# A change to a kernel

A Trainium2 kernel in raw Bass. Each change is traced through the code before it is run; then its result is given, and at the end why.

## The inputs

From the reference program:

~~~python
kernel_name = 'mk_prb_d1_jaxref_r4_49d362'
~~~

The reference program's inputs, by name, type and shape:

~~~text
L0_attn_x: float32 [4, 512, 512]
L0_attn_Win: float32 [2048, 512]
L0_attn_Wconv: float32 [1024, 1, 4]
L0_attn_bconv: float32 [1024]
L0_attn_Wx: float32 [160, 1024]
L0_attn_Wdt: float32 [1024, 128]
L0_attn_bdt: float32 [1024]
L0_attn_Wout: float32 [512, 1024]
L0_attn_A_log: float32 [1024, 16]
L0_attn_D: float32 [1024]
L0_ffn_w_gating: float32 [2, 512, 2048]
L0_ffn_w_linear: float32 [2048, 512]
~~~

## The kernel

This version passes the check below. Parts that the changes do not touch are left out, as marked.

~~~python
from contextlib import ExitStack
import concourse.bass as bass
from concourse import mybir
F32 = mybir.dt.float32
F32R = mybir.dt.float32r
BF16 = mybir.dt.bfloat16
FP8 = mybir.dt.float8e4
U8 = mybir.dt.uint8
ALU = mybir.AluOpType
ACT = mybir.ActivationFunctionType
P = 128
B, L, H = 4, 512, 512
DI, N, TAPS, R = 1024, 16, 4, 128
HID = 2048
T = B * L
HT = H // P
LT = L // P
KU = DI // P
EPS = 1e-5
FP8_MAX = 240.0
Z_CAP = 30.0
C_TAP, C_BCONV, C_BDT, C_D, NCOL = 0, 4, 5, 6, 7
CHUNK = 2048
CHUNKS = (2 * H // P * HID + HID // P * H) // CHUNK
CHUNKS_PER_B = CHUNKS // B
NS = 2
G = N // NS
G_AHEAD = 6
SLOTS = 4
WINS = 4
DTS = 4
EARLY = 5
PRODS = 8
M = N - 1
PROD0_ADDED = 8
HIDS = (3, 3, 3, 3, 4)
FFN_UNITS, MOST = len(HIDS), max(HIDS)
GATE = {4: 8, 5: 0, 6: 8, 7: 4}
OUT_A = {4: 12, 5: 10, 6: 0, 7: 0}
OUT_A_ADDED = {(5, 6): 0, (6, 5): 1, (6, 9): 2, (7, 9): 3}
LIN = {4: (), 5: ((0, 6),), 6: ((1, 4), (2, 12)), 7: ((3, 8),)}
LIN_MADE = {h: k for k in LIN for h, _ in LIN[k]}
LIN_COPIED = {(5, 15): 0, (6, 12): 1, (7, 6): 2, (7, 15): 3}
def build(nc, x, xT, win_hs, win_gate, wdt, wx, cols, alog, wffn, wout, outT):
    dram = [nc.dram_tensor(name, shape, dt, kind="Internal").ap() for name, shape, dt in (
        ("xnT_d", [B, P, HT * L], F32), ("xn8_d", [B, P, HT * L], U8), ("unit_d", [B * KU, P, 3 * L], F32),
        ("bc_d", [B, 2 * N, L], F32), ("w8_d", [CHUNKS, P, CHUNK], U8))]
    with ExitStack() as both:
        ident = both.enter_context(nc.sbuf_tensor("ident", [P, P], F32))
        neg_a = both.enter_context(nc.sbuf_tensor("neg_a", [P, KU, N], F32))
        b_all = [both.enter_context(nc.sbuf_tensor(f"b_all{g}", [P, NS, L], F32)) for g in range(G_AHEAD)]
        b_loaded = [both.enter_context(nc.semaphore(f"b_loaded{g}")) for g in range(G)]
        block_a(nc, x, win_hs, wx, wdt, cols, alog, wffn, ident, neg_a, b_all, b_loaded, dram)
        block_b(nc, xT, win_gate, wout, outT, ident, neg_a, b_all, b_loaded, dram)
def block_a(nc, x, win_hs, wx, wdt, cols, alog, wffn, ident, neg_a, b_all, b_loaded, dram):
    xnT_d, xn8_d, unit_d, bc_d, w8_d = dram
    with ExitStack() as ctx:
        def sb(name, shape, dt=F32):
            return ctx.enter_context(nc.sbuf_tensor(name, shape, dt))
        def ps(name, shape):
            return ctx.enter_context(nc.psum_tensor(name, shape, F32))
        def sem(name):
            return ctx.enter_context(nc.semaphore(name))
        x_rest = sb("x_rest", [P, (B - 1) * LT, H])
        stats = sb("stats", [P, LT, 6])
        moments = sb("moments", [P, LT, 2])
        vare, sd, rstd, newton = (sb(n, [P, LT]) for n in ("vare", "sd", "rstd", "newton"))
        xn = sb("xn", [P, LT, H])
        xnT = sb("xnT", [P, HT, L])
        xnT_hi = sb("xnT_hi", [P, HT, L], F32R)
        xnT_lo = sb("xnT_lo", [P, HT, L], F32R)
        xn8 = sb("xn8", [P, HT, L], U8)
        cols_sb = sb("cols_sb", [P, KU, NCOL])
        win_sb = sb("win_sb", [P, WINS, HT * P])
        win_hi = sb("win_hi", [P, KU, HT * P], F32R)
        win_lo = sb("win_lo", [P, KU, HT * P], F32R)
        wx_hi = sb("wx_hi", [P, KU, R + 2 * N], F32R)
        wx_lo = sb("wx_lo", [P, KU, R + 2 * N], F32R)
        wdt_sb = sb("wdt_sb", [P, DI])
        conv = sb("conv", [P, 2, L])
        hs = sb("hs", [P, KU, L])
        hs_hi = sb("hs_hi", [P, 2, L], F32R)
        hs_lo = sb("hs_lo", [P, 2, L], F32R)
        hsd = sb("hsd", [P, 2, L])
        dtin = sb("dtin", [P, L])
        bc = sb("bc", [2 * N, L])
        soft = sb("soft", [P, 3, L])
        dt_du = sb("dt_du", [P, DTS, 2, L])
        wf = sb("wf", [P, CHUNK])
        wx_sb = wf[:, 0:KU * (R + 2 * N)].rearrange("p (k r) -> p k r", k=KU)
        w8 = sb("w8", [P, CHUNK], U8)
        tp = [ps(f"tp{i}", [P, L]) for i in range(2)]
        proj = [ps(f"proj{i}", [P, L]) for i in range(3)]
        dt_ps = ps("dt_ps", [P, L])
        bc_ps = ps("bc_ps", [P, L])
        z_bank = [ps("z_ps", [P, L]), dt_ps, bc_ps]
        ident_zero, ident_ready = sem("ident_zero"), sem("ident_ready")
        const_loaded, wdt_loaded = sem("const_loaded"), sem("wdt_loaded")
        alog_loaded, neg_a_ready = sem("alog_loaded"), sem("neg_a_ready")
        x_loaded, x_rest_loaded = sem("x_loaded"), sem("x_rest_loaded")
        var_ready, sd_ready = sem("var_ready"), sem("sd_ready")
        xn_ready, xn_used = sem("xn_ready"), sem("xn_used")
        tp_ready, xnT_ready, xnT_stored = sem("tp_ready"), sem("xnT_ready"), sem("xnT_stored")
        xn8_stored = sem("xn8_stored")
        wf_loaded, w8_ready, w8_stored = sem("wf_loaded"), sem("w8_ready"), sem("w8_stored")
        win_loaded, win_split = [sem(f"win_loaded{i}") for i in range(WINS)], sem("win_split")
        win_hi_ready, wx_hi_ready, wx_split = sem("win_hi_ready"), sem("wx_hi_ready"), sem("wx_split")
        lo_ready = sem("lo_ready")
        hs_hi_ready, hs_lo_ready, ssm_summed = sem("hs_hi_ready"), sem("hs_lo_ready"), sem("ssm_summed")
        proj_ready, tap_ready, conv_ready, hs_ready = sem("proj_ready"), sem("tap_ready"), sem("conv_ready"), sem("hs_ready")
        hsd_ready, hsd_stored = sem("hsd_ready"), [sem(f"hsd_stored{i}") for i in range(2)]
        ssm_copied, bc_stored = sem("ssm_copied"), sem("bc_stored")
# ... lines 113 to 118 left out
        def row(tensor, n):
            return tensor[bass.ds(n, 1), :, :].rearrange("o p n -> p (o n)")
        def run_batches(eng, body):
            with eng.Fori(0, B - 1) as b:
                body(b, False)
            body(B - 1, True)
        @block.sync
        def _(sp):
            def wait(semaphore, value):
                sp.wait_ge(semaphore, value)
                sp.sem_inc(waited, 1)
            def load_x(b):
                tiles = x_rest[:, (b - 1) * LT:b * LT, :] if b else xn[:, :, :]
                sp.dma_start(tiles, x[b * L:(b + 1) * L, :].rearrange("(t p) h -> p t h", p=P)
                             ).then_inc(x_rest_loaded if b else x_loaded, 16)
            def load_chunk(c):
                sp.dma_start(wf[:, :], row(wffn, c)).then_inc(wf_loaded, 16)
# ... lines 136 to 152 left out
                def chunk(i):
                    c = b * CHUNKS_PER_B + i
                    wait(w8_ready, c + 1)
                    sp.dma_start(row(w8_d, c), w8[:, :]).then_inc(w8_stored, 16)
                    if not (last and i == CHUNKS_PER_B - 1):
                        load_chunk(c + 1)
# ... lines 159 to 184 left out
            for stored in dt_du_stored:
                wait(stored, 16 * B * (KU // DTS) + 16)
        @block.gpsimd
        def _(pool):
            nc.gpsimd.memset(ident[:, :], 0.0).then_inc(ident_zero, 1)
            pool.wait_ge(ident_zero, 1)
            nc.gpsimd.affine_select(out=ident[:, :], in_=ident[:, :], compare_op=ALU.not_equal, fill=1.0,
                                    base=0, pattern=[[-1, P]], channel_multiplier=1).then_inc(ident_ready, 1)
            for k in range(KU):
                pool.wait_ge(win_hi_ready, k + 1)
                nc.gpsimd.tensor_tensor(win_lo[:, k, :], win_sb[:, k % WINS, :], win_hi[:, k, :], ALU.subtract).then_inc(win_split, 1)
                if k == WINS:
                    pool.wait_ge(wx_hi_ready, 1)
                    nc.gpsimd.tensor_tensor(wx_lo[:, :, :], wx_sb, wx_hi[:, :, :], ALU.subtract).then_inc(wx_split, 1)
            def body(b, last):
                for k in range(KU):
                    pool.wait_ge(hs_hi_ready, b * KU + k + 1)
                    pool.wait_ge(ssm_summed, b * KU + k + 1)
                    nc.gpsimd.tensor_tensor(hs_lo[:, k % 2, :], hs[:, k, :], hs_hi[:, k % 2, :], ALU.subtract).then_inc(hs_lo_ready, 1)
                for k in range(KU):
                    pool.wait_ge(dt_ready, b * KU + k + 1 + KU)
                    nc.gpsimd.tensor_tensor(dt_du[:, k % DTS, 1, :], dt_du[:, k % DTS, 0, :], hs[:, k, :], ALU.mult).then_inc(du_ready, 1)
            run_batches(pool, body)
        @block.vector
        def _(dve):
            LN_LINKS, CONV_LINKS = 7, TAPS - 2
            links = [0]
            def link(ins):
                links[0] += 1
                ins.then_inc(dve_done, 1)
                dve.wait_ge(dve_done, links[0])
            def statistics(x_tile):
                for t in range(LT):
                    ins = nc.vector.bn_stats(out=stats[:, t, :], in_=x_tile(t))
                link(ins)
                dve.sem_inc(waited, 1)
                for t in range(LT):
                    ins = nc.vector.bn_aggr(out=moments[:, t, :], in_=stats[:, t, :])
                link(ins)
                nc.vector.tensor_scalar(vare[:, :], moments[:, :, 1], EPS, None, ALU.add).then_inc(var_ready, 1)
            def normalise(b, x_tile):
                dve.wait_ge(sd_ready, b + 1)
                link(nc.vector.reciprocal(rstd[:, :], sd[:, :]))
                link(nc.vector.tensor_tensor(newton[:, :], rstd[:, :], rstd[:, :], ALU.mult))
                link(nc.vector.tensor_tensor(newton[:, :], newton[:, :], vare[:, :], ALU.mult))
                link(nc.vector.tensor_scalar(newton[:, :], newton[:, :], -0.5, 1.5, ALU.mult, ALU.add))
                link(nc.vector.tensor_tensor(rstd[:, :], rstd[:, :], newton[:, :], ALU.mult))
                for t in range(LT):
                    ins = nc.vector.tensor_scalar(xn[:, t, :], x_tile(t), moments[:, t, 0:1], rstd[:, t:t + 1],
                                                  ALU.subtract, ALU.mult)
                ins.then_inc(xn_ready, 1)
            def low_tiles(b, first, last):
                for h in range(first, last):
                    dve.wait_ge(xnT_ready, b * HT + h + 1 + 2)
                    nc.vector.tensor_tensor(xnT_lo[:, h, :], xnT[:, h, :], xnT_hi[:, h, :], ALU.subtract).then_inc(lo_ready, 1)
            dve.sem_inc(dt_ready, KU)
            dve.wait_ge(x_loaded, 16)
            statistics(lambda t: xn[:, t, :])
            normalise(0, lambda t: xn[:, t, :])
            for k in range(KU):
                if k == WINS:
                    low_tiles(0, 0, HT)
                dve.wait_ge(win_loaded[k % WINS], 16 * (k // WINS) + 16)
                nc.vector.tensor_copy(win_hi[:, k, :], win_sb[:, k % WINS, :]).then_inc(win_hi_ready, 1)
            dve.wait_ge(const_loaded, 32)
            def convolve(b, k):
                dve.wait_ge(tap_ready, b * KU + k + 1)
                for back in range(1, TAPS):
                    ins = nc.vector.scalar_tensor_tensor(
                        out=conv[:, k % 2, back:L], in0=proj[k % 3][:, 0:L - back],
                        scalar=cols_sb[:, k, C_TAP + TAPS - 1 - back:C_TAP + TAPS - back],
                        in1=conv[:, k % 2, back:L], op0=ALU.mult, op1=ALU.add)
                    if back < TAPS - 1:
                        link(ins)
                ins.then_inc(conv_ready, 1)
            convolve(0, 0)
            dve.wait_ge(neg_a_ready, 1)
            nc.vector.tensor_scalar(neg_a[:, :, :], neg_a[:, :, :], -1.0, None, ALU.mult).then_inc(neg_a_ready, 1)
            dve.wait_ge(x_rest_loaded, 16 * (B - 1))
            def body(b, last):
                def next_tile(t):
                    return x_rest[:, bass.ds(b * LT + t, 1), :].rearrange("p o h -> p (o h)")
                links[0] = b * (LN_LINKS + KU * CONV_LINKS) + LN_LINKS + CONV_LINKS
                for k in range(KU):
# ... lines 269 to 275 left out
                    if k in (1, 4, 7):
# ... lines 277 to 279 left out
                        dve.sem_inc(waited, 1)
                        nc.vector.tensor_scalar(w8[:, :].bitcast(FP8), wf[:, :], FP8_MAX, -FP8_MAX,
                                                ALU.min, ALU.max, saturate=False).then_inc(w8_ready, 1)
                if not last:
                    low_tiles(b + 1, 0, HT - 1)
                def capped(k):
                    dve.wait_ge(dt_mm, b * KU + k + 1)
                    if k >= 3:
                        dve.wait_ge(dt_ready, b * KU + k - 2 + KU)
                    nc.vector.tensor_scalar(soft[:, k % 3, :], z_bank[k % 3][:, :], cols_sb[:, k, C_BDT:C_BDT + 1], Z_CAP,
                                            ALU.add, ALU.min).then_inc(z_ready, 1)
                capped(0)
# ... lines 292 to 294 left out
                for k in range(KU):
                    dve.wait_ge(soft_ready, b * KU + k + 1)
                    dve.wait_ge(dt_du_stored[k % DTS], b * (16 * KU // DTS) + 16 * (k // DTS) + 16)
                    nc.vector.scalar_tensor_tensor(
                        out=dt_du[:, k % DTS, 0, :], in0=z_bank[k % 3][:, :], scalar=cols_sb[:, k, C_BDT:C_BDT + 1],
                        in1=soft[:, k % 3, :], op0=ALU.add, op1=ALU.max).then_inc(dt_ready, 1)
# ... lines 301 to 306 left out
        def _(act):
            def copy_tiles(b, first, last):
                for h in range(first, last):
                    act.wait_ge(tp_ready, b * HT + h + 1)
                    if h == 0:
                        act.wait_ge(xnT_stored, b * 16 + 16)
                        act.wait_ge(xn8_stored, b * 16 + 16)
                    nc.scalar.activation(xnT_hi[:, h, :], tp[h % 2][:, :], ACT.Copy)
                    nc.scalar.activation(xn8[:, h, :].bitcast(FP8), tp[h % 2][:, :], ACT.Copy, saturate=False)
                    nc.scalar.activation(xnT[:, h, :], tp[h % 2][:, :], ACT.Copy).then_inc(xnT_ready, 1)
            def deviation(b):
                act.wait_ge(var_ready, b + 1)
                nc.scalar.activation(sd[:, :], vare[:, :], ACT.Sqrt).then_inc(sd_ready, 1)
# ... lines 320 to 327 left out
            def newest_tap(b, k):
                act.wait_ge(proj_ready, b * KU + k + 1)
                if k >= 2:
                    act.wait_ge(hs_ready, b * KU + k - 1)
                nc.scalar.activation(conv[:, k % 2, :], proj[k % 3][:, :], ACT.Identity,
                                     bias=cols_sb[:, k, C_BCONV:C_BCONV + 1],
                                     scale=cols_sb[:, k, C_TAP + TAPS - 1:C_TAP + TAPS]).then_inc(tap_ready, 1)
# ... lines 335 to 338 left out
                def silu(k):
                    act.wait_ge(conv_ready, b * KU + k + 1)
                    act.wait_ge(du_ready, b * KU + k + 1)
                    if k == 0:
                        act.wait_ge(hsd_ready, b * KU + 1)
                    nc.scalar.activation(hs[:, k, :], conv[:, k % 2, :], ACT.Silu).then_inc(hs_ready, 1)
                def high_part(k):
                    act.wait_ge(hs_ready, b * KU + k + 1)
                    act.wait_ge(ssm_summed, b * KU + k + 1)
                    nc.scalar.activation(hs_hi[:, k % 2, :], hs[:, k, :], ACT.Copy).then_inc(hs_hi_ready, 1)
                def skip_term(k):
                    act.wait_ge(hs_ready, b * KU + k + 1)
                    act.wait_ge(hsd_stored[k % 2], b * (16 * KU // 2) + 16 * (k // 2) + 16)
                    nc.scalar.activation(hsd[:, k % 2, :], hs[:, k, :], ACT.Copy,
                                         scale=cols_sb[:, k, C_D:C_D + 1]).then_inc(hsd_ready, 1)
# ... lines 354 to 385 left out
        def _(pe):
            def transposes(b, first, last):
                for h in range(first, last):
                    if h == 0:
                        pe.wait_ge(xn_ready, b + 1)
                    pe.wait_ge(xnT_ready, b * HT + h + 1)
                    for t in range(LT):
                        ins = nc.tensor.transpose(tp[h % 2][:, t * P:(t + 1) * P], xn[:, t, h * P:(h + 1) * P], ident[:, :])
                    ins.then_inc(tp_ready, 1)
            def products(bank, hi, lo, high, low, start, stop):
                nc.tensor.matmul(bank, hi, low, start=start, stop=False)
                nc.tensor.matmul(bank, lo, high, start=False, stop=False)
                return nc.tensor.matmul(bank, hi, high, start=False, stop=stop)
# ... lines 399 to 422 left out
                def ssm_inputs(k):
                    pe.wait_ge(hs_lo_ready, b * KU + k + 1)
                    if k == 0:
                        pe.wait_ge(dt_ready, b * KU + KU)
                    high, low = hs_hi[:, k % 2, :], hs_lo[:, k % 2, :]
                    products(dt_ps[:, :], wx_hi[:, k, 0:R], wx_lo[:, k, 0:R], high, low, k == 0, k == KU - 1)
                    products(bc_ps[0:2 * N, :], wx_hi[:, k, R:], wx_lo[:, k, R:], high, low, k == 0, k == KU - 1
                             ).then_inc(ssm_summed, 1)
                def project_dt(k):
                    if k >= 3:
                        pe.wait_ge(dt_ready, b * KU + k - 2 + KU)
                    nc.tensor.matmul(z_bank[k % 3][:, :], wdt_sb[:, k * P:(k + 1) * P], dtin[:, :],
                                     start=True, stop=True).then_inc(dt_mm, 1)
                for k in range(2, KU):
                    project(b, k)
                    if k >= 3:
                        ssm_inputs(k - 3)
                if not last:
                    transposes(b + 1, 0, 2)
                ssm_inputs(KU - 3)
                ssm_inputs(KU - 2)
                if not last:
                    transposes(b + 1, 2, 3)
                ssm_inputs(KU - 1)
                if not last:
                    transposes(b + 1, 3, 4)
                pe.wait_ge(ssm_copied, b + 1)
                for k in range(KU):
                    project_dt(k)
                    if k in (2, 5) and not last:
                        project(b + 1, k // 3)
            run_batches(pe, body)
def pe_pieces(k):
    pieces = [[] for _ in range(1 + N)]
    def group(after, name, h=0):
        for c in range(4):
            pieces[1 + after + c].append((name, h, c))
    if k < FFN_UNITS:
        for i in range(2 * HIDS[k]):
            pieces[i].append(("ffn", i, 0))
    if k < HT:
        ends = k == HT - 1
        group(8 if ends else 6, "gate")
        group(4 if ends else 10, "out_b", k)
    else:
        group(GATE[k], "gate")
        for h, after in LIN[k]:
            group(after, "lin", h)
        group(OUT_A[k], "out_a", k - HT)
    return pieces
def bank_plan():
    order = []
    for k in range(KU):
        for n, pieces in enumerate(pe_pieces(k)):
            if n == 1:
                order.append((k, "back", 0))
            order += [(k, name, h) for name, h, c in pieces if c == 0]
    plan = {}
    for n, group in enumerate(order):
        twice = [(g, True, i) for i, g in enumerate(order)] + [(g, False, i) for i, g in enumerate(order[:n])]
        plan[group] = (n % 3, [(g, wrapped) for g, wrapped, i in reversed(twice) if i % 3 == n % 3][:3])
    return plan
def block_b(nc, xT, win_gate, wout, outT, ident, neg_a, b_all, b_loaded, dram):
    xnT_d, xn8_d, unit_d, bc_d, w8_d = dram
    plan = bank_plan()
    with ExitStack() as ctx:
        def sb(name, shape, dt=F32):
            return ctx.enter_context(nc.sbuf_tensor(name, shape, dt))
        def ps(name, shape):
            return ctx.enter_context(nc.psum_tensor(name, shape, F32))
        def sem(name):
            return ctx.enter_context(nc.semaphore(name))
        b_all = b_all + [sb(f"b_all{g}", [P, NS, L]) for g in range(G_AHEAD, G)]
        c_all = [sb(f"c_all{g}", [P, NS, L]) for g in range(G)]
        unit = sb("unit", [P, 2, 3, L])
        wgate = sb("wgate", [P, 2, HT * P])
        xnT = sb("xnT_b", [P, HT, L])
        xn8 = sb("xn8_b", [P, HT, L], U8)
        wout_sb = sb("wout_sb", [P, KU, H])
        wlin = sb("wlin", [P, HID // P, H], U8)
        wffn = sb("wffn", [P, 2, MOST, HT, 2, P], U8)
        y2 = sb("y2", [P, KU, L])
        sg = sb("sg", [P, L])
        dbu = sb("dbu", [P, SLOTS, L])
        early = sb("early", [P, EARLY, L])
        prod = sb("prod", [P, PRODS, L])
        prod0 = sb("prod0", [P, L])
        gate_bf = sb("gate_bf", [P, MOST, L], BF16)
        up_bf = sb("up_bf", [P, MOST, L], BF16)
        act8 = sb("act8", [P, HID // P, L], U8)
        ffn_bf = sb("ffn_bf", [P, HT, L], BF16)
        ident_bf = sb("ident_bf", [P, P], BF16)
        acc = sb("acc", [P, HT, L])
        y_t = sb("y_t", [P, L])
        da = [ps(f"da{i}", [P, L]) for i in range(SLOTS)]
        yT = ps("yT", [P, L])
        mm = [ps(f"mm{i}", [P, L]) for i in range(3)]
        const_loaded = sem("const_loaded_b")
        c_loaded = [sem(f"c_loaded{g}") for g in range(G)]
        unit_loaded = [sem(f"unit_loaded{i}") for i in range(2)]
        wgate_loaded = [sem(f"wgate_loaded{i}") for i in range(2)]
        wffn_loaded = [sem(f"wffn_loaded{i}") for i in range(2)]
        xnT_loaded, xn8_loaded = sem("xnT_loaded"), sem("xn8_loaded")
        acc_loaded = [sem(f"acc_loaded{h}") for h in range(HT)]
        out_stored = [sem(f"out_stored{h}") for h in range(HT)]
        da_ready, dbu_ready, scanned = sem("da_ready"), sem("dbu_ready"), sem("scanned")
        prod_ready, prod_used = sem("prod_ready"), sem("prod_used")
        prod0_ready, prod0_used = sem("prod0_ready"), sem("prod0_used")
        ident_bf_ready = sem("ident_bf_ready")
        y_t_ready, back_mm, y2_ready = sem("y_t_ready"), sem("back_mm"), sem("y2_ready")
        gate_mm, sg_ready = sem("gate_mm"), sem("sg_ready")
        ffn_mm, ffn_copied, gelu_ready = sem("ffn_mm"), sem("ffn_copied"), sem("gelu_ready")
        act_bf_ready, act8_ready = sem("act_bf_ready"), sem("act8_ready")
        lin_mm, lin_copied = sem("lin_mm"), sem("lin_copied")
        out_a_mm, out_a_added = sem("out_a_mm"), sem("out_a_added")
        out_b_mm, out_b_added = sem("out_b_mm"), sem("out_b_added")
        waited = sem("waited_b")
        block = ctx.enter_context(nc.Block())
        def ffn_groups(b, k):
            return b * (2 * HID // P) + 2 * sum(HIDS[:k])
        def wffn_loads(b, k):
            return b * (16 * sum(HIDS[k % 2::2])) + 16 * sum(HIDS[k % 2:k + 1:2])
        def bank_read(b, k, name, at):
            if name == "ffn":
                return ffn_copied, ffn_groups(b, k) + at + 1
            if name == "gate":
                return sg_ready, b * KU + k + 1
            if name == "back":
                return y2_ready, b * KU + k
            if name == "out_b":
                return out_b_added, b * HT + k + 1
            return {"lin": lin_copied, "out_a": out_a_added}[name], b * HT + at + 1
        def unit_loads(b, k):
            return b * (16 * KU // 2) + 16 * (k // 2) + 16
        def run_units(eng, body):
            for k in range(HT):
                body(0, k, True)
            with eng.Fori(0, B - 1) as b:
                for k in range(HT, KU):
                    body(b, k, False)
                for k in range(HT):
                    body(b + 1, k, False)
            for k in range(HT, KU):
                body(B - 1, k, False)
        def row(tensor, n):
            return tensor[bass.ds(n, 1), :, :].rearrange("o p n -> p (o n)")
        @block.sync
        def _(sp):
            def wait(semaphore, value):
                sp.wait_ge(semaphore, value)
                sp.sem_inc(waited, 1)
            def load_unit(u, slot):
                sp.dma_start(unit[:, slot, :, :].rearrange("p w l -> p (w l)"), row(unit_d, u)).then_inc(unit_loaded[slot], 16)
            def load_wgate(k):
                sp.dma_start(wgate[:, k % 2, :], win_gate[k]).then_inc(wgate_loaded[k % 2], 16)
            def load_states(b, g, all_, first, loaded):
                src = bc_d[bass.ds(b, 1), first + g * NS:first + (g + 1) * NS, :].rearrange("o n l -> o (n l)")
                sp.dma_start(all_[g][:, :, :].rearrange("p n l -> p (n l)"),
                             src.broadcast_to([P, NS * L])).then_inc(loaded[g], 16)
            def load_wffn(k):
                for j in range(HIDS[k]):
                    tile = sum(HIDS[:k]) + j
                    sp.dma_start(wffn[:, k % 2, j, :, :, :].rearrange("p h s c -> p (h s c)"),
                                 w8_d[tile // 2, :, tile % 2 * (CHUNK // 2):(tile % 2 + 1) * (CHUNK // 2)]).then_inc(wffn_loaded[k % 2], 16)
            def load_xnT(b):
                sp.dma_start(xnT[:, :, :].rearrange("p k l -> p (k l)"), row(xnT_d, b)).then_inc(xnT_loaded, 16)
            def load_xn8(b):
                sp.dma_start(xn8[:, :, :].rearrange("p k l -> p (k l)"), row(xn8_d, b)).then_inc(xn8_loaded, 16)
            def load_acc(b, h):
                sp.dma_start(acc[:, h, :], xT[h * P:(h + 1) * P, bass.ds(b * L, L)]).then_inc(acc_loaded[h], 16)
            def store_out(b, h):
                wait(out_b_added, b * HT + h + 1 + HT)
                sp.dma_start(outT[h * P:(h + 1) * P, bass.ds(b * L, L)], acc[:, h, :]).then_inc(out_stored[h], 16)
            load_unit(0, 0)
            load_states(0, 0, c_all, N, c_loaded)
            load_xn8(0)
            load_wffn(0)
            for g in range(1, G):
                if g >= G_AHEAD:
                    load_states(0, g, b_all, 0, b_loaded)
                load_states(0, g, c_all, N, c_loaded)
                if g == 4:
                    load_wgate(0)
                    load_xnT(0)
            load_unit(1, 1)
            load_wgate(1)
            load_wffn(1)
            sp.dma_start(wlin[:, :, :].rearrange("p (c k) h -> p c (k h)", c=4),
                         w8_d[HID // P // 2:CHUNKS, :, :].rearrange("c p n -> p c n")).then_inc(const_loaded, 16)
            sp.dma_start(wout_sb[:, :, :], wout).then_inc(const_loaded, 16)
            for h in range(HT):
                load_acc(0, h)
            def loads(b, k, opening):
                u = b * KU + k
                last_batch = isinstance(b, int) and not opening
                if not (opening and k == 0) and not (last_batch and k == KU - 1):
                    wait(da_ready, u * N)
                    wait(dbu_ready, u * N)
                    wait(prod_used, u * M - M + PRODS)
                    load_unit(u + 1, (k + 1) % 2)
                    wait(gate_mm, u)
                    load_wgate((k + 1) % KU)
                if k < FFN_UNITS - 1 and not (opening and k == 0):
                    wait(ffn_mm, ffn_groups(b, k))
                    load_wffn(k + 1)
                if k == FFN_UNITS and not last_batch:
                    wait(ffn_mm, ffn_groups(b, k))
                    load_wffn(0)
                    load_xn8(b + 1)
                if k == KU - 1 and not last_batch:
                    for g in range(G):
                        wait(dbu_ready, u * N + (g + 1) * NS)
                        load_states(b + 1, g, b_all, 0, b_loaded)
                        wait(prod_ready, u * M + (g + 1) * NS - 1)
                        if g == 0:
                            wait(prod0_ready, u + 1)
                        load_states(b + 1, g, c_all, N, c_loaded)
                        if g == 4:
                            wait(gate_mm, u + 1)
                            load_xnT(b + 1)
            def outs(b, k):
                store_out(b - 1, k)
                wait(out_stored[k], b * 16)
                load_acc(b, k)
            for k in range(HT):
                loads(0, k, True)
            with sp.Fori(0, B - 1) as b:
                for k in range(HT, KU):
                    loads(b, k, False)
                for k in range(HT):
                    loads(b + 1, k, False)
                    if k >= 1:
                        outs(b + 1, k - 1)
                outs(b + 1, HT - 1)
            for k in range(HT, KU):
                loads(B - 1, k, False)
            for h in range(HT):
                store_out(B - 1, h)
            for h in range(HT):
                wait(out_stored[h], 16 * B)
        @block.scalar
        def _(act):
            def sum_of(u):
                act.wait_ge(prod_used, u * M + M + PRODS - 1)
                nc.scalar.activation(y_t[:, :], yT[:, :], ACT.Copy).then_inc(y_t_ready, 1)
            def body(b, k, opening):
                u = b * KU + k
                before = (k - 1) % KU
                first = opening and k == 0
                for n in range(N):
                    if n == EARLY and not first:
                        act.wait_ge(gate_mm, u)
                        if not (opening and k == 1):
                            act.wait_ge(y2_ready, u - 1)
                        nc.scalar.activation(sg[:, :], mm[plan[(before, "gate", 0)][0]][:, :], ACT.Silu).then_inc(sg_ready, 1)
                        if before < FFN_UNITS:
                            act.wait_ge(ffn_copied, ffn_groups(b, k))
                            tiles = gate_bf[:, 0:HIDS[before], :]
                            nc.scalar.activation(tiles, tiles, ACT.Gelu_apprx_tanh).then_inc(gelu_ready, 1)
                        nc.scalar.preload_act_table_set("natural_log_exp_and_others")
                        sum_of(u - 1)
                    if n == 0:
                        act.wait_ge(unit_loaded[k % 2], unit_loads(b, k))
                    if n >= EARLY:
                        act.wait_ge(prod_ready, u * M + n - SLOTS)
                    elif not first:
                        act.wait_ge(scanned, u * N - N + n + 1)
                    nc.scalar.activation(da[n % SLOTS][:, :] if n >= EARLY else early[:, n, :], unit[:, k % 2, 0, :], ACT.Exp,
                                         scale=neg_a[:, k, n:n + 1]).then_inc(da_ready, 1)
                    if k < FFN_UNITS and 0 <= n - 6 < 2 * HIDS[k]:
                        j, s = divmod(n - 6, 2)
                        if j == 0 and s == 0 and not first:
                            act.wait_ge(act8_ready, b * FFN_UNITS + k)
                        act.wait_ge(ffn_mm, ffn_groups(b, k) + n - 6 + 1)
                        nc.scalar.activation((gate_bf, up_bf)[s][:, j, :], mm[plan[(k, "ffn", n - 6)][0]][:, :],
                                             ACT.Copy).then_inc(ffn_copied, 1)
                    if (k, n) in LIN_COPIED:
                        h = LIN_COPIED[k, n]
                        act.wait_ge(lin_mm, b * HT + h + 1)
                        act.wait_ge(out_b_mm, b * HT)
                        nc.scalar.activation(ffn_bf[:, h, :], mm[plan[(LIN_MADE[h], "lin", h)][0]][:, :], ACT.Copy).then_inc(lin_copied, 1)
            nc.scalar.activation(ident_bf[:, :], ident[:, :], ACT.Copy).then_inc(ident_bf_ready, 1)
            nc.scalar.preload_act_table_set("natural_log_exp_and_others")
            run_units(act, body)
            act.wait_ge(gate_mm, B * KU)
            act.wait_ge(y2_ready, B * KU - 1)
            nc.scalar.activation(sg[:, :], mm[plan[(KU - 1, "gate", 0)][0]][:, :], ACT.Silu).then_inc(sg_ready, 1)
            sum_of(B * KU - 1)
        @block.gpsimd
        def _(pool):
            def body(b, k, opening):
                u = b * KU + k
                for n in range(N):
                    if n == 0:
                        pool.wait_ge(unit_loaded[k % 2], unit_loads(b, k))
                    if k == 0 and n % NS == 0:
                        pool.wait_ge(b_loaded[n // NS], b * 16 + 16)
                    if not (opening and k == 0 and n < SLOTS):
                        pool.wait_ge(scanned, u * N + n - SLOTS + 1)
                    nc.gpsimd.tensor_tensor(dbu[:, n % SLOTS, :], unit[:, k % 2, 1, :], b_all[n // NS][:, n % NS, :], ALU.mult).then_inc(dbu_ready, 1)
                    if n == SLOTS:
                        if opening and k == 0:
                            pool.wait_ge(scanned, 1)
                        if k == 0:
                            pool.wait_ge(c_loaded[0], b * 16 + 16)
                        nc.gpsimd.tensor_tensor(prod0[:, :], prod0[:, :], c_all[0][:, 0, :], ALU.mult).then_inc(prod0_ready, 1)
            run_units(pool, body)
        @block.vector
        def _(dve):
            def times_c(b, k, n):
                u = b * KU + k
                dve.wait_ge(scanned, u * N + n + 1)
                dve.wait_ge(prod_used, u * M + n)
                if k == 0 and (n == 1 or n % NS == 0):
                    dve.wait_ge(c_loaded[n // NS], b * 16 + 16)
                nc.vector.tensor_tensor(prod[:, n % PRODS, :], da[n % SLOTS][:, :], c_all[n // NS][:, n % NS, :], ALU.mult).then_inc(prod_ready, 1)
            def gated(u, k, bank):
                dve.wait_ge(back_mm, u + 1)
                dve.wait_ge(sg_ready, u + 1)
                nc.vector.tensor_tensor(y2[:, k, :], bank[:, :], sg[:, :], ALU.mult).then_inc(y2_ready, 1)
            def add_first_half(b, h):
                dve.wait_ge(acc_loaded[h], b * 16 + 16)
                dve.wait_ge(out_a_mm, b * HT + h + 1)
                nc.vector.tensor_tensor(acc[:, h, :], mm[plan[(HT + h, "out_a", h)][0]][:, :], acc[:, h, :],
                                        ALU.add).then_inc(out_a_added, 1)
            def add_second_half(b, h, bank):
                dve.wait_ge(out_b_mm, b * HT + h + 1)
                dve.wait_ge(out_a_added, b * HT + h + 1)
                nc.vector.tensor_tensor(acc[:, h, :], bank[:, :], acc[:, h, :], ALU.add).then_inc(out_b_added, 1)
            def body(b, k, opening):
                u = b * KU + k
                first = opening and k == 0
                for n in range(N):
                    dve.wait_ge(da_ready, u * N + n + 1)
                    dve.wait_ge(dbu_ready, u * N + n + 1)
                    if n == 0 and not first:
                        dve.wait_ge(prod0_used, u)
                    if 0 < n < SLOTS and not first:
                        dve.wait_ge(prod_ready, u * M + n - SLOTS + 1)
                    state = prod0 if n == 0 else da[n % SLOTS]
                    nc.vector.tensor_tensor_scan(state[:, :], early[:, n, :] if n < EARLY else state[:, :], dbu[:, n % SLOTS, :], 0.0,
                                                 ALU.mult, ALU.add).then_inc(scanned, 1)
                    if n > 1:
                        times_c(b, k, n - 1)
                    elif n == 0 and k > 0:
                        times_c(b, k - 1, N - 1)
                    elif n == 0 and not opening:
                        times_c(b - 1, KU - 1, N - 1)
                    if n == 3 and 1 <= k < HT and not opening:
                        add_second_half(b - 1, k - 1, mm[plan[(k - 1, "out_b", k - 1)][0]])
                    if n == 4 and 1 <= k <= FFN_UNITS:
                        tiles = gate_bf[:, 0:HIDS[k - 1], :]
                        dve.wait_ge(gelu_ready, b * FFN_UNITS + k)
                        nc.vector.tensor_tensor(tiles, tiles, up_bf[:, 0:HIDS[k - 1], :], ALU.mult).then_inc(act_bf_ready, 1)
                    if n == 5 and 1 <= k <= FFN_UNITS:
                        dve.wait_ge(act_bf_ready, b * FFN_UNITS + k)
                        dve.sem_inc(waited, 1)
                        nc.vector.tensor_scalar(act8[:, sum(HIDS[:k - 1]):sum(HIDS[:k]), :].bitcast(FP8), gate_bf[:, 0:HIDS[k - 1], :],
                                                FP8_MAX, -FP8_MAX, ALU.min, ALU.max, saturate=False).then_inc(act8_ready, 1)
                    if n == 6 and not first:
                        gated(u - 1, (k - 1) % KU, mm[plan[(k, "back", 0)][0]])
                    if (k, n) in OUT_A_ADDED:
                        add_first_half(b, OUT_A_ADDED[k, n])
                    if n == N - 1 and k == HT - 1 and not opening:
                        add_second_half(b - 1, k, mm[plan[(k, "out_b", k)][0]])
            run_units(dve, body)
            times_c(B - 1, KU - 1, N - 1)
            gated(B * KU - 1, KU - 1, mm[0])
            for h in range(HT):
                add_second_half(B - 1, h, mm[(h + 1) % 3])
        @block.tensor
        def _(pe):
            def back(u, bank):
                pe.wait_ge(y_t_ready, u + 1)
                for t in range(LT):
                    ins = nc.tensor.transpose(bank[:, t * P:(t + 1) * P], y_t[:, t * P:(t + 1) * P], ident[:, :])
                ins.then_inc(back_mm, 1)
            def project_out(bank, h, c, first):
                return nc.tensor.matmul(bank[:, :], wout_sb[:, c, h * P:(h + 1) * P], y2[:, c, :],
                                        start=(c == first), stop=(c == KU // 2 - 1))
            def add_ffn(bank, b, h):
                pe.wait_ge(lin_copied, b * HT + h + 1)
                return nc.tensor.matmul(bank[:, :], ident_bf[:, :], ffn_bf[:, h, :], start=False, stop=True)
            def take_bank(b, k, group, opening):
                bank, befores = plan[(k,) + group]
                for (kb, name, at), wrapped in befores:
                    if not (opening and (wrapped or name == "out_b" or (name == "back" and kb == 0))):
                        pe.wait_ge(*bank_read(b - 1 if wrapped else b, kb, name, at))
                        if name != "out_b":
                            break
                return mm[bank]
            group_bank = {}
            def beside(b, k, piece, opening):
                name, h, c = piece
                if name == "out_b" and opening:
                    return
                if name == "ffn":
                    j, s = divmod(h, 2)
                    if h == 0:
                        pe.wait_ge(wffn_loaded[k % 2], wffn_loads(b, k))
                        if k == 0:
                            pe.wait_ge(xn8_loaded, b * 16 + 16)
                    bank = take_bank(b, k, (name, h), opening)
                    pe.sem_inc(waited, 1)
                    for f in range(HT):
                        ins = nc.tensor.matmul(bank[:, :], wffn[:, k % 2, j, f, s, :].bitcast(FP8), xn8[:, f, :].bitcast(FP8),
                                               start=(f == 0), stop=(f == HT - 1))
                    ins.then_inc(ffn_mm, 1)
                    return
                if c == 0:
                    group_bank[name] = take_bank(b, k, (name, h), opening)
                bank = group_bank[name]
                if name == "gate":
                    if c == 0:
                        pe.wait_ge(wgate_loaded[k % 2], unit_loads(b, k))
                        if k == 0:
                            pe.wait_ge(xnT_loaded, b * 16 + 16)
                    ins = nc.tensor.matmul(bank[:, :], wgate[:, k % 2, c * P:(c + 1) * P], xnT[:, c, :],
                                           start=(c == 0), stop=(c == 3))
                    done = gate_mm
                elif name == "lin":
                    if c == 0:
                        pe.wait_ge(const_loaded, 32)
                        pe.wait_ge(act8_ready, b * FFN_UNITS + FFN_UNITS)
                        pe.sem_inc(waited, 1)
                    for i in range(4 * c, 4 * c + 4):
                        ins = nc.tensor.matmul(bank[:, :], wlin[:, i, h * P:(h + 1) * P].bitcast(FP8), act8[:, i, :].bitcast(FP8),
                                               start=(i == 0), stop=(i == HID // P - 1))
                    done = lin_mm
                elif name == "out_a":
                    if c == 0:
                        pe.wait_ge(const_loaded, 32)
                        pe.wait_ge(y2_ready, b * KU + KU // 2)
                    ins = project_out(bank, h, c, 0)
                    done = out_a_mm
                else:
                    if c == 0:
                        pe.wait_ge(y2_ready, b * KU)
# ... lines 861 to 866 left out
            def add_state(product, last):
                for t in range(LT):
                    ins = nc.tensor.matmul(yT[:, t * P:(t + 1) * P], product[:, t * P:(t + 1) * P], ident[:, :],
                                           start=False, stop=last, is_transpose=True, skip_group_check=True)
                return ins
            def body(b, k, opening):
                u = b * KU + k
                first = opening and k == 0
                before, *after = pe_pieces(k)
                for piece in before:
                    beside(b, k, piece, opening)
                pe.wait_ge(unit_loaded[k % 2], unit_loads(b, k))
                if not first:
                    pe.wait_ge(y_t_ready, u)
                for t in range(LT):
                    nc.tensor.matmul(yT[:, t * P:(t + 1) * P], unit[:, k % 2, 2, t * P:(t + 1) * P], ident[:, :],
                                     start=(t == 0), stop=False, is_transpose=True, skip_group_check=True)
                if not first:
                    back(u - 1, take_bank(b, k, ("back", 0), opening))
                for n, pieces in enumerate(after):
                    if n > 0:
                        pe.wait_ge(prod_ready, u * M + n)
                        add_state(prod[:, n % PRODS, :], n == N - 1).then_inc(prod_used, 1)
                    if n == PROD0_ADDED:
                        pe.wait_ge(prod0_ready, u + 1)
                        add_state(prod0, False).then_inc(prod0_used, 1)
                    for piece in pieces:
                        beside(b, k, piece, opening)
            pe.sem_inc(prod_used, PRODS - 1)
            pe.wait_ge(ident_bf_ready, 1)
# ... lines 897 to 912 left out
def kernel(L0_attn_x, L0_attn_Win, L0_attn_Wconv, L0_attn_bconv, L0_attn_Wx, L0_attn_Wdt, L0_attn_bdt,
# ... lines 914 to 938 left out
    args = [nc.dram_tensor(name, a.shape, mybir.dt.from_np(a.dtype), kind="ExternalInput").ap() for name, a in arrays.items()]
    outT = nc.dram_tensor("out", (H, T), F32, kind="ExternalOutput").ap()
# ... lines 941 to 944 left out
~~~

## The check

Each version is built for the chip and then run in the instruction-level simulator with its race detector on. The run must end, and the outputs must be finite and agree with the reference within bounds. A version can fail by a data race, a semaphore race, a deadlock, NaN or inf, wrong values, a read of memory that it has not written, or a refusal by the build. The simulator fills memory that was never written with NaN and refuses most reads of bytes that still belong to an earlier tile. The race detector takes semaphore waits and drains, with what follows from them, as order. Queue order serves between TensorE's matmuls and transposes, except in the row-tile case below; on another engine it does not order a compute instruction's write after an earlier compute instruction's read, whatever the distance. It also counts as data races, when nothing orders them, two engines on one PSUM bank and 32-partition quadrant, reads included; two matmuls from different row tiles of one tiling mode into one bank and quadrant; and two Pool instructions in which different Q7 cores both read or both write the same 16 partitions, the cores being counted from each operand's start partition. A wait on an engine's compute instruction covers its earlier compute instructions. Most reads of SBUF or PSUM bytes last written under another tensor's name are refused, padding included.

## Change 1, to the kernel above

~~~diff
--- before.py
+++ after.py
@@ -29,7 +29,7 @@
 SLOTS = 4
 WINS = 4
 DTS = 4
-EARLY = 5
+EARLY = 6
 PRODS = 8
 M = N - 1
 PROD0_ADDED = 8
@@ -506,7 +506,7 @@
         dbu = sb("dbu", [P, SLOTS, L])
         early = sb("early", [P, EARLY, L])
         prod = sb("prod", [P, PRODS, L])
-        prod0 = sb("prod0", [P, L])
+        prod0 = early[:, 0, :]
         gate_bf = sb("gate_bf", [P, MOST, L], BF16)
         up_bf = sb("up_bf", [P, MOST, L], BF16)
         act8 = sb("act8", [P, HID // P, L], U8)
@@ -685,8 +685,10 @@
                         act.wait_ge(unit_loaded[k % 2], unit_loads(b, k))
                     if n >= EARLY:
                         act.wait_ge(prod_ready, u * M + n - SLOTS)
+                    elif n > 0 and not first:
+                        act.wait_ge(scanned, u * N - N + n + 1)
                     elif not first:
-                        act.wait_ge(scanned, u * N - N + n + 1)
+                        act.wait_ge(prod0_used, u)
                     nc.scalar.activation(da[n % SLOTS][:, :] if n >= EARLY else early[:, n, :], unit[:, k % 2, 0, :], ACT.Exp,
                                          scale=neg_a[:, k, n:n + 1]).then_inc(da_ready, 1)
                     if k < FFN_UNITS and 0 <= n - 6 < 2 * HIDS[k]:
@@ -725,7 +727,7 @@
                             pool.wait_ge(scanned, 1)
                         if k == 0:
                             pool.wait_ge(c_loaded[0], b * 16 + 16)
-                        nc.gpsimd.tensor_tensor(prod0[:, :], prod0[:, :], c_all[0][:, 0, :], ALU.mult).then_inc(prod0_ready, 1)
+                        nc.gpsimd.tensor_tensor(prod0, prod0, c_all[0][:, 0, :], ALU.mult).then_inc(prod0_ready, 1)
             run_units(pool, body)
         @block.vector
         def _(dve):
@@ -755,12 +757,12 @@
                 for n in range(N):
                     dve.wait_ge(da_ready, u * N + n + 1)
                     dve.wait_ge(dbu_ready, u * N + n + 1)
-                    if n == 0 and not first:
-                        dve.wait_ge(prod0_used, u)
                     if 0 < n < SLOTS and not first:
                         dve.wait_ge(prod_ready, u * M + n - SLOTS + 1)
-                    state = prod0 if n == 0 else da[n % SLOTS]
-                    nc.vector.tensor_tensor_scan(state[:, :], early[:, n, :] if n < EARLY else state[:, :], dbu[:, n % SLOTS, :], 0.0,
+                    if SLOTS < n < EARLY:
+                        dve.wait_ge(prod_ready, u * M + n - SLOTS)
+                    state = prod0 if n == 0 else da[n % SLOTS][:, :]
+                    nc.vector.tensor_tensor_scan(state, early[:, n, :] if n < EARLY else state, dbu[:, n % SLOTS, :], 0.0,
                                                  ALU.mult, ALU.add).then_inc(scanned, 1)
                     if n > 1:
                         times_c(b, k, n - 1)
@@ -768,13 +770,13 @@
                         times_c(b, k - 1, N - 1)
                     elif n == 0 and not opening:
                         times_c(b - 1, KU - 1, N - 1)
-                    if n == 3 and 1 <= k < HT and not opening:
+                    if n == 4 and 1 <= k < HT and not opening:
                         add_second_half(b - 1, k - 1, mm[plan[(k - 1, "out_b", k - 1)][0]])
-                    if n == 4 and 1 <= k <= FFN_UNITS:
+                    if n == 5 and 1 <= k <= FFN_UNITS:
                         tiles = gate_bf[:, 0:HIDS[k - 1], :]
                         dve.wait_ge(gelu_ready, b * FFN_UNITS + k)
                         nc.vector.tensor_tensor(tiles, tiles, up_bf[:, 0:HIDS[k - 1], :], ALU.mult).then_inc(act_bf_ready, 1)
-                    if n == 5 and 1 <= k <= FFN_UNITS:
+                    if n == 6 and 1 <= k <= FFN_UNITS:
                         dve.wait_ge(act_bf_ready, b * FFN_UNITS + k)
                         dve.sem_inc(waited, 1)
                         nc.vector.tensor_scalar(act8[:, sum(HIDS[:k - 1]):sum(HIDS[:k]), :].bitcast(FP8), gate_bf[:, 0:HIDS[k - 1], :],
~~~

### Trace

1. Hunks in order.
 - `EARLY` goes from 5 to 6: `early` becomes `[P, 6, L]`, and every `n < EARLY`, `n >= EARLY`, `n == EARLY` test moves.
 - `prod0` becomes the view `early[:, 0, :]`; its own tensor goes.
 - ACT: for `n > 0` below `EARLY` the wait stays `scanned`; for n = 0 it becomes `prod0_used, u`.
 - Pool: `prod0` is passed without an index.
 - DVE: the n = 0 wait on `prod0_used` goes; `if SLOTS < n < EARLY` adds a `prod_ready` wait at n = 5; `state` is now an access pattern.
 - DVE side work moves one step: `add_second_half` 3 to 4, the gelu product 4 to 5, the fp8 cast 5 to 6.

2. Space and operand form. `early` grows by 2048 bytes per partition and `prod0` gives back 2048, so the total is unchanged. `add_state(prod0, False)` slices `product[:, t * P:(t + 1) * P]`; the other call passes `prod[:, n % PRODS, :]`, also an access pattern, so the same slicing applies. The view has 128 partitions and 512 contiguous fp32. Pool reads and writes only SBUF here. All SBUF inputs of the scan start at partition 0, so the Trainium skill's cross-quadrant hold does not arise.

3. Who writes `early[:, 0, :]` before it is read? In unit 0 ACT writes it with Exp and raises `da_ready` to 1. The scan waits `da_ready, 1`, reads it as in0 and writes the same bytes as output. Exact elementwise overlap carries no half-way offset, so the 2x_2P partial-overlap warning of the Trainium skill's VectorE page does not bite; each element is read where it is written. All writes carry the name `early`.

4. Life of those bytes through unit u. Scan 0 raises `scanned` to 16u+1. Pool at n = 4 waits `scanned, u * N + n - SLOTS + 1` = 16u+1, multiplies in place, raises `prod0_ready` to u+1. PE at n = 8 waits `prod0_ready, u + 1`, reads, raises `prod0_used` to u+1. ACT in unit u+1 at n = 0 waits `prod0_used` = u+1 before Exp overwrites. The chain ACT, DVE, Pool, PE, ACT is closed by semaphores, each on the accessing instruction.

5. Does the dropped DVE wait leave a hole? Scan 0 of unit u still needs PE's read from unit u-1 to be over. It waits `da_ready, u * N + 1`, raised by the Exp that itself followed `prod0_used, u`. The race detector counts what follows from waits, so this order stands. For u = 0 (`first`) there is no earlier user.

6. Remaining early slots. Exp 1 to 5 of unit u wait `scanned, u * N - N + n + 1`; for n = 5, u = 1 that is 6, scan 5 of unit 0, the reader of `early[:, 5, :]`. Correct for the new slot.

7. PSUM slot da[1] at n = 5. Formerly ACT wrote it after `prod_ready, u*M+1`; now the scan writes it fresh. Its last reader is product 1 of the same unit, issued at DVE n = 2. The new wait at n = 5 is `prod_ready, u * M + 1`, exactly that product, so the write-after-read has its semaphore. At n = 4 the condition `SLOTS < n` is false: da[0] was last read by product 12 of the former unit, counted (u-1)*15+12. At n = 1 DVE waited `prod_ready, 15u-2` = (u-1)*15+13, which covers it. In unit 0 da[0] has no earlier use.

8. ACT's first da write is now n = 6 into da[2], after `prod_ready, u*M+2`, the product reading scan 2's output. n = 7 waits 3 for da[3], n = 8 waits 4 for da[0], n = 9 waits 5 for da[1]. Scan 6 reads da[2] after `da_ready, 16u+7`. No bank is open to ACT and DVE at once.

9. Can ACT's new n = 0 wait close a cycle? It holds unit u until PE has passed n = 8 of unit u-1. PE needs products up to 8 there, made at DVE n = 9 of unit u-1, and `prod0_ready` from Pool n = 4. Only product 15 waits on unit u's scan 0, and PE uses it at n = 15, after `prod0_used` is raised.
 PE pieces up to n = 7 of unit u-1 must also be free. The group order from `pe_pieces` gives: k = 5 gate at 0..3 and lin 0 at 6, whose bank was out_a 0, added at (5,6); k = 6 out_a 2 at 0 over lin 0, copied at (5,15), and lin 1 at 4 over out_a 1, added at (6,5); k = 7 out_a 3 over gate 6, whose Silu is ACT's n = 6 of unit 7, and gate at 4 over lin 2, copied at (7,6). For k = 0..4 the occupants are ffn banks copied by ACT n = 13 at latest in the same unit, the unit's `back`, released by DVE n = 6's `y2_ready`, or earlier groups. None needs ACT of unit u. No cycle.

10. The `n == EARLY` block now precedes Exp 6. It waits `gate_mm, u` (PE unit u-1), `y2_ready, u - 1` (DVE n = 6 of unit u-1), its own `ffn_copied`, and `prod_used, u*M+7`, meaning all 15 products of unit u-1 after the starting 7. The last product is made at DVE n = 0 of unit u, which needs only Exp 0. DVE at n = 5 waits `gelu_ready`; this block has no need of DVE past n = 0 of the unit. Had the gelu product stayed at n = 4 it would also have been reachable; at n = 5 it is.

11. The cast at n = 6 versus ACT's copy. At ACT n = 6 Exp 6 is issued first, then the copy waits `act8_ready, b*5+k`. DVE runs scan 6, product 5 (`prod_used, u*M+5`, satisfied by unit u-1's uses), then the cast, which waits `act_bf_ready` from n = 5. Meanwhile PE's ffn 2 shares ffn 0's bank and stalls at n = 1 for `ffn_copied`; DVE needs nothing past that for the cast. Then `gated` needs `back_mm`, already issued before ffn 1. ffn 3 waits for that `y2_ready`. The chain advances. The copy still cannot overwrite `gate_bf` or `up_bf` early, as `act8_ready` follows both reads.
 For k = 5, PE's lin 0 at n = 6 waits for act8; DVE n = 6 needs PE for `back`, for out_a 0 of unit 4 and, at product 5's `prod_used`, for unit 4's uses. Clear.

12. `add_second_half` at n = 4. Its `out_b_mm` comes from PE in unit u-1. A later PE group on that bank waits `out_b_added` through `take_bank`, and the store waits it too, so both follow the moved step. DVE n = 4 needs exps 0..4 only, all ahead of ACT's block; a PE ffn 0 held by it is released. The last lines of `beside` are left out; the diff does not touch them.

13. Batch change. Pool's k = 0 needs `b_loaded[0]`, loaded after `dbu_ready` 2 of unit 7's count; scan 0 of the next unit then makes product 15, which the last `c_all` load waits for. Exp 0's added need, PE n = 8 of unit 7, has its products from that unit and old C states. The loads still advance.

14. Weighing. Arithmetic is unchanged: the same Exp, scan and product with a different home for two states. The riskiest new access is ACT's Exp into `early[:, 0, :]` while PE may still read the old product; `act.wait_ge(prod0_used, u)` closes it. Next is the scan into da[1] at n = 5, closed by its own `prod_ready` wait. No fault was found, so the forecast is a pass.

Verdict before the run: it passes the check (chance of passing: 91 in 100).

### Result

The version passed the check.

## Why change 1 passed

A near version deadlocked:

~~~text
DeadlockException: Deadlock detected!
simulate(): machine quiescent with 10 timeline(s) still parked — deadlock:
  Core 0: ACT waits for DVE, DVE waits for ACT.
  The program has branches, so an instruction said to be still to come may never run.
  Core 0: ACT is stuck at I-2498 (EventSemaphore, just before kernel.py:699): act8_ready (Sem202) is 0 and must be >= 1. DVE I-4681 (TensorScalarPtr, kernel.py:780) would add 1, but comes 10 instructions after I-4666, where DVE is stuck; 9 more instructions would add to it.
[cut]
~~~

From that version to this one:

~~~diff
--- before.py
+++ after.py
@@ -760,4 +760,6 @@
                     if 0 < n < SLOTS and not first:
                         dve.wait_ge(prod_ready, u * M + n - SLOTS + 1)
+                    if SLOTS < n < EARLY:
+                        dve.wait_ge(prod_ready, u * M + n - SLOTS)
                     state = prod0 if n == 0 else da[n % SLOTS][:, :]
                     nc.vector.tensor_tensor_scan(state, early[:, n, :] if n < EARLY else state, dbu[:, n % SLOTS, :], 0.0,
@@ -769,11 +771,11 @@
                     elif n == 0 and not opening:
                         times_c(b - 1, KU - 1, N - 1)
-                    if n == 5 and 1 <= k < HT and not opening:
+                    if n == 4 and 1 <= k < HT and not opening:
                         add_second_half(b - 1, k - 1, mm[plan[(k - 1, "out_b", k - 1)][0]])
-                    if n == 7 and 1 <= k <= FFN_UNITS:
+                    if n == 5 and 1 <= k <= FFN_UNITS:
                         tiles = gate_bf[:, 0:HIDS[k - 1], :]
                         dve.wait_ge(gelu_ready, b * FFN_UNITS + k)
                         nc.vector.tensor_tensor(tiles, tiles, up_bf[:, 0:HIDS[k - 1], :], ALU.mult).then_inc(act_bf_ready, 1)
-                    if n == 8 and 1 <= k <= FFN_UNITS:
+                    if n == 6 and 1 <= k <= FFN_UNITS:
                         dve.wait_ge(act_bf_ready, b * FFN_UNITS + k)
                         dve.sem_inc(waited, 1)
~~~

The easiest place to break is the loop between ACT and DVE inside one unit. With `EARLY = 6`, ACT at n = 6 issues Exp 6 and then, for the first ffn copy, waits `act.wait_ge(act8_ready, b * FFN_UNITS + k)`. It issues no Exp 7 until DVE's fp8 cast has run.

The line that keeps this right is `if n == 6 and 1 <= k <= FFN_UNITS:` on DVE. The cast follows scan 6, which waits `da_ready, u * N + 7`, raised by Exp 6, issued ahead of the copy. The product it needs stands at n = 5, after scan 5.

The near version had these at n = 7 and n = 8. At b = 0, k = 1 the copy waits for `act8_ready` 1, as the message prints ("is 0 and must be >= 1"). Scan 7 needs `da_ready` 16 + 8 = 24, and ACT has given only 23. The message says DVE waits for ACT and that the increment lies 10 instructions past I-4666; it does not print that wait, which is likely scan 7's `da_ready`.

The rule comes from the code: a DVE step that ACT awaits at its n = 6 may need no Exp later than 6.

On a chip. No chip run of this version is shown, and a pass in the simulator leaves that open.

The trace in hindsight. Step 11 decided it: Exp 6 precedes the copy, and the cast at n = 6 needs nothing later from ACT. Step 10 supplied the other half, since the Silu and gelu block needs DVE only up to n = 0 of its unit.

Step 12 is false in "a PE ffn 0 held by it is released". Counting `bank_plan` groups, out_b of k = 0 is index 8, and k = 1 has ffn 0 at 9, back at 10, ffn 1 at 11; 11 shares bank 2 with 8, so the held group is ffn 1. The same holds for k = 2 and 3 (17 and 20, 26 and 29). The order still advances, as DVE n = 4 needs nothing from that group. The pass settles the doubt over a cycle; step 12 left unseen lines of `beside` aside.

To carry over. When a producer loop's step count moves, as `EARLY` does here, check for each cross-engine wait that the awaited engine's step needs no item that the waiting engine issues only after that wait.
